# A change to a kernel

A Trainium2 kernel in raw Bass. Each change is traced through the code before it is run; then its result is given, and at the end why.

## The inputs

From the reference program:

~~~python
kernel_name = 'mk_gnn_preln_d2_gnn_r16_6fbc54'
~~~

The reference program's inputs, by name, type and shape:

~~~text
x: float32 [6250, 64]
src: int32 [200000]
dst: int32 [200000]
edge_attr_16: float32 [200000, 16]
L0_gnn_Wl1: float32 [64, 64]
L0_gnn_Wr1: float32 [64, 64]
L0_gnn_a1: float32 [4, 16]
L0_gnn_b1: float32 [64]
L0_gnn_Wl2: float32 [64, 64]
L0_gnn_Wr2: float32 [64, 64]
L0_gnn_a2: float32 [4, 16]
L0_gnn_b2: float32 [64]
L0_gnn_Wl3: float32 [64, 64]
L0_gnn_Wr3: float32 [64, 64]
L0_gnn_a3: float32 [4, 16]
L0_gnn_b3: float32 [64]
L1_gnn_W_edge: float32 [64, 16]
L1_gnn_b_edge: float32 [64]
L1_gnn_W1: float32 [64, 64]
L1_gnn_b1: float32 [64]
L1_gnn_gamma: float32 [64]
L1_gnn_beta: float32 [64]
L1_gnn_W2: float32 [64, 64]
L1_gnn_b2: float32 [64]
~~~

## The kernel

This version passes the check below. Parts that the changes do not touch are left out, as marked.

~~~python
from contextlib import ExitStack
import numpy as np
import concourse.bass as bass
from concourse import mybir
ALU = mybir.AluOpType
ACT = mybir.ActivationFunctionType
# ... lines 7 to 12 stand in the diff
N, C, H, O = 6250, 64, 4, 16
E, KE = 200000, 16
LAYERS = 3
G = 16
# ... lines 17 to 32 stand in the diff
HALF = HO // 2 + 1
V = H * HO
TW = C + H
WW = TW + C
ROW = V + H
# ... lines 38 to 44 left out
def build(nc, t):
    with ExitStack() as ctx:
        def sb(name, shape, dt=F32):
            return ctx.enter_context(nc.sbuf_tensor("sb_" + name, shape, dt))
        def sem(name):
            return ctx.enter_context(nc.semaphore(name))
        def two(name):
            return [sem(f"{name}{k}") for k in range(2)]
        xl_table = nc.dram_tensor("xl_table", (NB, TW), F32, kind="Internal").ap()
        xr_table = nc.dram_tensor("xr_table", (NB, C), F32, kind="Internal").ap()
        marks = nc.dram_tensor("marks", (EP + NB, C), F32, kind="Internal").ap()
        state_rows = nc.dram_tensor("state_rows", (EP + 1 + P, ROW), F32, kind="Internal").ap()
        agg_rows = nc.dram_tensor("agg_rows", (EP + 1 + P, C), F32, kind="Internal").ap()
# ... lines 58 to 72 stand in the diff
        ranks_i = sb("ranks_i", [P, 2, B], I32)
# ... lines 74 to 80 stand in the diff
        dst_before_i = wide[:, B * SR + J:B * SR + 2 * J].bitcast(I32)
# ... lines 82 to 102 stand in the diff
        w_gat = sb("w_gat", [C, LAYERS, WW])
        wa = sb("wa", [C, LAYERS, C])
# ... lines 105 to 137 left out
        xl = sb("xl", [P, 2, G, TW])
# ... lines 139 to 143 left out
        lr = sb("lr", [P, G, C])
        e_in = sb("e_in", [P, 2, H, G1])
# ... lines 146 to 156 stand in the diff
        v_heads = v_turn[:, 0:C, :].rearrange("p (o h) g -> p g h o", h=H)
        v_denom = v_turn[:, C:V, :]
        v_lin = v_in[:, 0:C, :]
        lin_run = s_run[:, 0:C, :]
        zT = wide[0:C, 0:NB]
        uT = wide[0:C, NB:2 * NB]
        pG = ctx.enter_context(nc.psum_tensor("pG", [P, 4, 512], F32))
        pT, pP = pG[:, 0:2, :], pG[:, 2:4, :]
        pB = ctx.enter_context(nc.psum_tensor("pB", [P, 2048], F32))
        xr = pB[:, 0:C * G].rearrange("p (c g) -> p c g", g=G)
        at = C * G
        f_flat = pB[:, at:at + HALF * H * G1]
        f_half = f_flat.rearrange("p (o h g) -> p o h g", h=H, g=G1)
        at += HALF * H * G1
        w_turn = pB[:, at:at + H * G].rearrange("p (h g) -> p h g", h=H)
        a_turn = pB[:, at + H * G:at + H * G + C]
        pE = pB[:, 0:1024]
        same_half = pB[:, C * G:C * G + C // 2 * G1]
# ... lines 175 to 178 left out
        s_zero, s_filled, s_wblk0 = sem("zeros_ready"), sem("tables_zeroed"), sem("w_blk_zeroed")
# ... lines 180 to 189 left out
        s_hT, s_hTc, s_pp, s_xlxr = sem("h_turned"), sem("hT_copied"), sem("xlxr_product"), sem("xlxr_copied")
        s_tab_l, s_tab_r = sem("xl_table_out"), sem("xr_table_out")
# ... lines 192 to 198 stand in the diff
        s_idx, s_mark, s_xl = two("idx_in"), two("mark_in"), two("xl_gathered")
        s_passed = sem("waits_passed")
# ... lines 201 to 208 stand in the diff
        s_rarg, s_rexp, s_rsc, s_rback = sem("run_args"), sem("run_exps"), sem("run_scans"), sem("run_carries_back")
# ... lines 210 to 222 left out
        def chain(eng, signal, base=0):
            count = [0]
            def done(ins):
                count[0] += 1
                ins.then_inc(signal, 1)
            def last():
                eng.wait_ge(signal, base + count[0])
            return done, last, count
        K_TURN, K_ENDS, K_NODE = 5, 11, 4 * GROUPS
        block = ctx.enter_context(nc.Block())
        @block.sync
        def _(sp):
# ... lines 235 to 269 left out
            for k in range(2):
                sp.dma_start(code[k], codes[k, :].partition_broadcast(P)).then_inc(s_code[k], 16)
# ... lines 272 to 278 stand in the diff
                             marks_runs[:, bass.ds(turn * (G * C), G * C)]).then_inc(s_mark[k], 16)
            def load_attr(turn, k):
                sp.dma_start(attr[:, k, :], t["attr_t"][bass.ds(turn, 1)].rearrange("a p q -> (a p) q")).then_inc(s_attr[k], 16)
# ... lines 282 to 288 stand in the diff
                    sp.wait_ge(s_xr, turn_all + 1)
# ... lines 290 to 317 stand in the diff
                    load_code(2 * i + (4 + k), k)
# ... lines 319 to 326 stand in the diff
                    for k in range(2):
                        attention_loads(l * TURNS + 2 * i + k, l * PAIRS + i, 2 * i + (2 + k), k, False, False)
# ... lines 329 to 340 stand in the diff
                    sp.wait_ge(s_pg[1], 2 * i + (LAYERS * TURNS + k + 1))
                    load_hot(2 * i + (2 + k), k)
# ... lines 343 to 351 left out
        def _(pool):
# ... lines 353 to 364 left out
            def turn_gathers(use, k, blocks):
                pool.wait_ge(s_used[k], use)
                pool.wait_ge(s_idx[k], (use + 1) * 16)
                pool.sem_inc(s_passed, 1)
                for j in blocks:
                    gather(xl[:, k, j, :], xl_table, idx[:, k, j:j + 1]).then_inc(s_xl[k], 16)
            with pool.Fori(0, LAYERS) as l:
# ... lines 372 to 388 left out
                pool.sem_inc(s_passed, 1)
                scatter(state_rows, mend_row[:, 0:1], mend[:, :]).then_inc(s_mended, 16)
                pool.wait_ge(s_mended, (l + 1) * 16)
                pool.sem_inc(s_passed, 1)
                for g in range(GROUPS):
                    for b in range(g * GB, (g + 1) * GB):
                        gather(node_rows[:, b, :], state_rows, last_edge[:, b:b + 1]).then_inc(s_nrow[g], 16)
# ... lines 396 to 402 stand in the diff
            pool.wait_ge(s_mend, LAYERS + 1)
# ... lines 404 to 413 left out
        def _(pe):
# ... lines 415 to 420 left out
            def pe_gather(copied, q, k):
                pe.wait_ge(s_rows[q], copied)
# ... lines 423 to 432 stand in the diff
                    pe.wait_ge(s_h, l * GROUPS + (g + 1))
                    pe.wait_ge(s_hTc, l * GROUPS + g)
                    pe.sem_inc(s_passed, 1)
                    for i in range(GB):
                        product = pe.transpose(place(pT, i)[0:C, :], h[:, g * GB + i, :], ident[:, :])
# ... lines 438 to 441 left out
                    for i in range(GB):
                        product = pe.matmul(product_place(i), hT[:, i, :], w_gat[:, bass.ds(l, 1), :].rearrange("c a w -> c (a w)"),
                                            start=True, stop=True)
                    product.then_inc(s_pp, 1)
                pe.wait_ge(s_parts, (l + 1) * GROUPS)
# ... lines 447 to 458 stand in the diff
                pe.transpose(pT[0:V, 0, 0:P], fin_s[:, :], ident[:, :])
                pe.transpose(pT[0:V, 0, P:2 * P], fin_m[:].rearrange("p o h -> p (o h)"), ident[:, :]).then_inc(s_finT, 1)
# ... lines 461 to 469 left out
            pe.sem_inc(s_passed, 1)
            with pe.Fori(0, PAIRS) as i:
                for k in range(2):
# ... lines 473 to 480 stand in the diff
                    for q in range(2):
                        product = pe.matmul(pE[:, q * 512:(q + 1) * 512], attr[:, k, q * P:(q + 1) * P], w_blk[:, :],
# ... lines 483 to 502 left out
            for g in range(GROUPS):
# ... lines 504 to 506 left out
                for i in range(GB):
                    b = g * GB + i
                    product = pe.matmul(pT[:, i // 4, (i % 4) * P:(i % 4) * P + C], zT[:, b * P:(b + 1) * P], w2t[:, :],
                                        start=True, stop=True)
                product.then_inc(s_o, 1)
        @block.scalar
        def _(act):
# ... lines 514 to 520 stand in the diff
                act.dma_start(table[ZERO_ROW + 1:ZERO_ROW + 1 + P, :], zeros[:, 0:width]).then_inc(s_filled, 16)
            with act.Fori(0, J * C // (B * C)) as i:
                act.dma_start(marks_runs[:, bass.ds(i * (B * C), B * C)], zeros[:, 0:B * C]).then_inc(s_filled, 16)
            act.wait_ge(s_std, 1)
            act.activation(stat[:, 2, :], stat[:, 1, :], ACT.Sqrt).then_inc(s_std, 1)
            def rows_copied(selected, used, q, k):
                act.wait_ge(s_sel[q], selected)
                act.wait_ge(s_used[k], used)
                lo, hi = SHARES[q]
                copy(xl[:, k, GD + lo:GD + hi, :], pG[:, lo:hi, 0:TW]).then_inc(s_rows[q], 1)
            def turn_masks(turn, k):
                copy(pick_turn[:, k], pick[:, :, bass.ds(turn * GE, GE)]).then_inc(s_mask, 1)
            def spread_same(scanned, turn):
                act.wait_ge(s_xr, scanned)
                copy(same_c[:, :, 1:G], same[:, bass.ds(turn, 1), 2:G1].to_broadcast([P, C, G - 1])).then_inc(s_same, 1)
            def spread_neg(turn):
                copy(neg_h[:, :, :], neg[:, bass.ds(turn, 1), :].to_broadcast([P, H, G1])).then_inc(s_e_carried, 1)
# ... lines 538 to 586 stand in the diff
                    copy(hT[:, 4:GB, :], pT[0:C, 1, 0:3 * P].rearrange("p (i q) -> p i q", i=3)).then_inc(s_hTc, 1)
                    act.wait_ge(s_pp, l * GROUPS + (g + 1))
                    for lo, both in ((0, pG[:, 2, 0:3 * WW]), (3, pG[:, 3, 0:3 * WW]), (6, pB[:, 0:WW])):
                        both = both.rearrange("p (i q) -> p i q", q=WW)
                        n = both.shape[1]
                        copy(XL[:, g * GB + lo:g * GB + lo + n, :], both[:, :, 0:TW])
                        ins = copy(XR[:, g * GB + lo:g * GB + lo + n, :], both[:, :, TW:WW])
                    ins.then_inc(s_xlxr, 1)
                act.wait_ge(s_masks, 1)
                act.wait_ge(s_start, l + 1)
                spread_same(l * TURNS, 0)
# ... lines 598 to 619 stand in the diff
                use = i + LAYERS * PAIRS
                turn = 2 * i + k
                turn_all = 2 * i + (k + LAYERS * TURNS)
                act.wait_ge(s_sel[0], turn_all)
# ... lines 624 to 645 stand in the diff
                copy(zT[:, (g * GB + 4) * P:(g + 1) * GB * P], pT[0:C, 1, 0:3 * P]).then_inc(s_zTc, 1)
                act.wait_ge(s_u, g + 1)
                for half, (lo, n) in enumerate(((0, 4), (4, 3))):
                    ins = act.activation(uT[:, (g * GB + lo) * P:(g * GB + lo + n) * P], pP[0:C, half, 0:n * P],
# ... lines 650 to 662 left out
        def _(dve):
            tt, ts, cp, red = dve.tensor_tensor, dve.tensor_scalar, dve.tensor_copy, dve.tensor_reduce
            def over(ap, n):
                return ap.unsqueeze(len(ap.shape)).to_broadcast(list(ap.shape) + [n])
# ... lines 667 to 669 left out
            def layernorm(dst, src, std_before, done, last):
# ... lines 671 to 676 left out
                ts(stat[:, 1, :], stat[:, 1, :], 1.0 / C, EPS, ALU.mult, ALU.add).then_inc(s_std, 1)
                dve.wait_ge(s_std, std_before + 2)
# ... lines 679 to 685 stand in the diff
            dve.memset(same[:, :, 0:1], 0.0)
# ... lines 687 to 770 left out
            done(tt(ranks_f[:, 3, :], ranks_f[:, 3, :], ranks_f[:, 1, :], ALU.subtract)); last()
            done(tt(ranks_f[:, 3, :], ranks_f[:, 3, :], ranks_f[:, 2, :], ALU.mult)); last()
            tt(first_edge[:, :], ranks_f[:, 1, :], ranks_f[:, 3, :], ALU.add).then_inc(s_index, 1)
# ... lines 774 to 785 stand in the diff
                dve.sem_inc(s_passed, 1)
                dve.wait_ge(s_pg[q], gathered)
                dve.sem_inc(s_passed, 1)
                lo, hi = SHARES[q]
                mask = [pick_turn[:, k, stage, lo:hi] for stage in range(3)]
                rows = pG[:, lo:hi, :]
                dve.copy_predicated(rows[:, :, 0:3 * TW], over(mask[0], 3 * TW), rows[:, :, 4 * TW:7 * TW]).then_inc(s_pick, 1)
                dve.wait_ge(s_pick, selects * 2 + 1)
                dve.sem_inc(s_passed, 1)
                dve.copy_predicated(rows[:, :, 0:2 * TW], over(mask[1], 2 * TW), rows[:, :, 2 * TW:4 * TW]).then_inc(s_pick, 1)
                dve.wait_ge(s_pick, selects * 2 + 2)
# ... lines 797 to 810 stand in the diff
                    dve.wait_ge(s_xr_carried, carried)
                dve.scalar_tensor_tensor(out=xr[:, :, 0], in0=xr_carry[:, :], scalar=same[:, turn, 1:2].rearrange("p a b -> p (a b)"), in1=mark[:, k, 0, :],
                                         op0=ALU.mult, op1=ALU.add).then_inc(s_xr_begun, 1)
                dve.wait_ge(s_xr_begun, turn_all + 1)
# ... lines 815 to 874 stand in the diff
                dve.wait_ge(s_xr_first, (l + 1) * 16)
                cp(xr_carry[:, :], xr_first[:, :]).then_inc(s_start, 1)
# ... lines 877 to 891 stand in the diff
            def run_ends(l):
                done, last, steps = chain(dve, s_ends, l * K_ENDS)
# ... lines 894 to 939 left out
            done, last, steps = chain(dve, s_pro, prologue_steps)
            done(tt(x[:], x[:], h[:], ALU.add)); last()
            layernorm(h[:], x[:], 2, done, last).then_inc(s_gin, 1)
            dve.wait_ge(s_gin, 1)
# ... lines 944 to 950 stand in the diff
            def linear_turn(i, k, first=False):
                turn = 2 * i + k
# ... lines 953 to 968 stand in the diff
                dve.sem_inc(s_used[k], 1)
                dve.sem_inc(s_ea_used, 1)
            linear_turn(0, 0, first=True)
            linear_turn(0, 1)
            with dve.Fori(1, PAIRS) as i:
                for k in range(2):
# ... lines 975 to 981 stand in the diff
            dve.tensor_tensor_scan(rs[0:C, 1:P + 1], cont[0:C, :], pT[0:C, 0, 0:P], 0.0, ALU.mult, ALU.add).then_inc(s_rsc, 1)
# ... lines 983 to 985 left out
            for g in range(GROUPS):
                sl = slice(g * GB, (g + 1) * GB)
# ... lines 988 to 1021 left out
    src = np.zeros(EP, np.int32)
# ... lines 1023 to 1061 left out
~~~

## The check

Each version is built for the chip and then run in the instruction-level simulator with its race detector on. The run must end, and the outputs must be finite and agree with the reference within bounds. A version can fail by a data race, a semaphore race, a deadlock, NaN or inf, wrong values, a read of memory that it has not written, or a refusal by the build. The simulator fills memory that was never written with NaN and refuses most reads of bytes that still belong to an earlier tile.

## Change 1, to the kernel above

~~~diff
--- before.py
+++ after.py
@@ -7,6 +7,7 @@
 AX = mybir.AxisListType
 F32 = mybir.dt.float32
 BF16 = mybir.dt.bfloat16
+F32R = mybir.dt.float32r
 I16 = mybir.dt.int16
 I32 = mybir.dt.int32
 P = 128
@@ -17,16 +18,17 @@
 J = 1568
 TURNS = J // G
 PAIRS = TURNS // 2
-SHARES = ((0, 2), (2, 3))
+SHARES = ((0, 2), (2, 4))
 GE = SHARES[-1][1]
 GD = G - GE
-GEL = (3, 3)
 EP = P * J
 B = 49
 NB = P * B
 GB = 7
 GROUPS = B // GB
 EC = GE * P
+HOT = GB * EC
+PARTS = 2
 ROUND = 1.5 * 2.0 ** 23
 G1 = G + 1
 HO = O + 1
@@ -58,15 +60,13 @@
         splitters = nc.dram_tensor("splitters", (SROWS,), I32, kind="Internal").ap()
         ranks = nc.dram_tensor("ranks", (1 + NB,), I32, kind="Internal").ap()
         codes = nc.dram_tensor("codes", (TURNS, EC), I16, kind="Internal").ap()
-        hots = nc.dram_tensor("hots", (TURNS, P, GB * EC), BF16, kind="Internal").ap()
+        hots = nc.dram_tensor("hots", (TURNS, P, HOT), F32, kind="Internal").ap()
         marks_runs = marks[0:EP, :].rearrange("(p j) c -> p (j c)", p=P)
         state_runs = state_rows[0:EP, :].rearrange("(p j) c -> p (j c)", p=P)
         agg_runs = agg_rows[0:EP, :].rearrange("(p j) c -> p (j c)", p=P)
         x = sb("x", [P, B, C])
         h = sb("h", [P, B, C])
-        XL = sb("XL", [P, B, TW])
         XR = sb("XR", [P, B, C])
-        node_rows = sb("node_rows", [P, B, ROW])
         recip = sb("recip", [P, B, H])
         stat = sb("stat", [P, 4, B])
         ranks_f = sb("ranks_f", [P, 4, B])
@@ -74,7 +74,16 @@
         search_row = sb("search_row", [P, B], I32)
         last_edge = sb("last_edge", [P, B], I32)
         first_edge = sb("first_edge", [P, B], I32)
-        wide = sb("wide", [P, 2 * NB + 256])
+        with ExitStack() as early:
+            hot_f = [early.enter_context(nc.sbuf_tensor(f"sb_hot_f{k}", [P, HOT], F32)) for k in range(2)]
+            wide = early.enter_context(nc.sbuf_tensor("sb_wide", [P, 2 * NB + 256], F32))
+        hot = [sb(f"hot{k}", [P, GB, EC], F32R) for k in range(2)]
+        hot_raw = [hot[k][:].rearrange("p m e -> p (m e)").bitcast(F32) for k in range(2)]
+        xl_parts = sb("xl_parts", [P, PARTS, B * TW], F32R)
+        xl_part = [xl_parts[:, k, :] for k in range(PARTS)]
+        sb("wide_rest", [P, 2 * NB + 256 - PARTS * B * TW])
+        node_rows = hot_f[0][:, 0:B * ROW].rearrange("p (b r) -> p b r", b=B)
+        XL = hot_f[1][:, 0:B * TW].rearrange("p (b r) -> p b r", b=B)
         searched = wide[:, 0:B * SR].rearrange("p (b r) -> p b r", b=B)
         searched_i = searched.bitcast(I32)
         dst_i = wide[:, B * SR:B * SR + J].bitcast(I32)
@@ -82,21 +91,19 @@
         split_s = sb("split_s", [P, SROWS // P], I32)
         split_all = XR[:].rearrange("p b c -> p (b c)")[:, 0:SROWS].bitcast(I32)
         split_hit = XR[:].rearrange("p b c -> p (b c)")[:, SROWS:2 * SROWS]
-        part_words = B * TW // 2
-        xl_part = [wide[:, k * part_words:(k + 1) * part_words].bitcast(BF16) for k in range(3)]
-        at = 3 * part_words
-        one_hot = [wide[:, at + k * GB * EC // 2:at + (k + 1) * GB * EC // 2].bitcast(BF16).rearrange("p (m e) -> p m e", m=GB)
-                   for k in range(2)]
-        at += GB * EC
+        at = PARTS * B * TW
+        staged = [wide[:, at + k * HOT // 2:at + (k + 1) * HOT // 2].bitcast(BF16).rearrange("p (m e) -> p m e", m=GB)
+                  for k in range(2)]
+        at += HOT
         code = [wide[:, at + k * EC // 2:at + (k + 1) * EC // 2].bitcast(I16) for k in range(2)]
         at += EC
-        left = wide[:, at:at + 2 * GB * TW].rearrange("p (a n) -> p a n", a=2)
-        at += 2 * GB * TW
+        left = wide[:, at:at + GB * TW]
+        at += GB * TW
         attr = wide[:, at:at + 4 * P].rearrange("p (k e) -> p k e", k=2)
+        assert at + 4 * P <= 2 * NB + 256
         ident = sb("ident", [P, P])
         node_no = sb("node_no", [P, B])
         code_no = sb("code_no", [P, GB])
-        src_r = sb("src_r", [P, 3, TURNS * GE])
         pick = sb("pick", [P, 3, TURNS * GE])
         pick_turn = sb("pick_turn", [P, 2, 3, GE], I32)
         run_no = sb("run_no", [P, 2])
@@ -146,11 +153,13 @@
         m_run = sb("m_run", [P, 2, H, G1])
         wf_arg = sb("wf_arg", [P, 2, H, G])
         v_in = sb("v_in", [P, V, G1])
+        v_g = sb("v_g", [P, G, C])
         s_run = sb("s_run", [P, V, G1])
         turn_out = sb("turn_out", [P, 2, G, ROW])
         pe_src = s[0:TURNS].rearrange("p g c -> p (g c)")[:, 0:EC].bitcast(I32)
         pe_tmp = s[0:TURNS].rearrange("p g c -> p (g c)")[:, EC:2 * EC]
         pe_code = lr[0:TURNS].rearrange("p g c -> p (g c)")[:, 0:EC // 2].bitcast(I16)
+        src_r = turn_out[:].rearrange("p k g r -> p (k g r)")[:, 0:3 * TURNS * GE].rearrange("p (a n) -> p a n", a=3)
         pe_src_r = lr[:].rearrange("p g c -> p (g c)")[:, EC:EC + TURNS * GE].bitcast(I32)
         src_r_flat = src_r[:, 0, :]
         v_turn = v_in[:, :, 1:G1]
@@ -192,7 +201,8 @@
         s_marked, s_xr_first = sem("marks_scattered"), sem("xr_first_in")
         s_start = sem("runs_started")
         s_src, s_code_cut, s_code_out = sem("pe_sources_in"), sem("codes_cut"), sem("codes_out")
-        s_code, s_hot, s_hot_out, s_hot_in = two("code_in"), two("one_hot_built"), two("one_hot_stored"), two("one_hot_in")
+        s_code, s_hot, s_wide = two("code_in"), two("one_hot_built"), two("one_hot_widened")
+        s_hot_out, s_hot_in = two("one_hot_stored"), two("one_hot_in")
         s_pg, s_sel, s_rows = two("pe_gathered"), two("rows_selected"), two("rows_copied")
         s_parts = sem("xl_parts_ready")
         s_part_steps, s_pick, s_mask = sem("dve_part_steps"), sem("dve_pick_steps"), sem("pick_masks_ready")
@@ -201,8 +211,8 @@
         s_xr_carried, s_xr_begun = sem("xr_carried"), sem("xr_begun")
         s_same, s_xrin, s_xr, s_added = sem("same_spread"), sem("xr_row_turned"), sem("xr_scanned"), sem("s_added")
         s_used = two("xl_used")
-        s_args, s_w, s_f = sem("softmax_args_ready"), sem("w_ready"), sem("f_ready")
-        s_e_carried, s_v_carried = sem("max_carried"), sem("sums_carried")
+        s_args, s_w, s_f, s_v = sem("softmax_args_ready"), sem("w_ready"), sem("f_ready"), sem("sums_inputs_ready")
+        s_e_carried = sem("max_carried")
         s_sums, s_out, s_stored = sem("sums_scanned"), sem("turn_out_ready"), two("turn_stored")
         s_turn = sem("dve_turn_steps")
         s_fin, s_finT = sem("run_ends_ready"), sem("run_ends_turned")
@@ -272,7 +282,6 @@
                 sp.dma_start(idx[:, k, :], t["src_edges"][:, k * G:(k + 1) * G]).then_inc(s_idx[k], 16)
             for k in range(2):
                 sp.wait_ge(s_hot[k], 1)
-                sp.dma_start(hots[k], one_hot[k].rearrange("p m e -> p (m e)")).then_inc(s_hot_out[k], 16)
                 sp.dma_start(code[k], codes[2 + k, :].partition_broadcast(P)).then_inc(s_code[k], 16)
             def load_mark(turn, k):
                 sp.dma_start(mark[:, k].rearrange("p g c -> p (g c)"),
@@ -282,7 +291,7 @@
             def load_idx(turn, k):
                 sp.dma_start(idx[:, k, :], t["src_edges"][:, bass.ds(turn * G, G)]).then_inc(s_idx[k], 16)
             def load_hot(turn, k):
-                sp.dma_start(one_hot[k].rearrange("p m e -> p (m e)"),
+                sp.dma_start(hot_raw[k],
                              hots[bass.ds(turn, 1)].rearrange("a p e -> (a p) e")).then_inc(s_hot_in[k], 16)
             def attention_loads(turn_all, use, ahead, k, fresh, last):
                 if not last:
@@ -290,28 +299,42 @@
                     load_mark(ahead, k)
                 sp.wait_ge(s_xl[k], (use + 1) * (16 * GD))
                 load_idx(ahead, k)
-                if fresh and not last:
-                    sp.wait_ge(s_hot[k], use + 2)
-                    sp.dma_start(hots[bass.ds(ahead, 1)].rearrange("a p e -> (a p) e"),
-                                 one_hot[k].rearrange("p m e -> p (m e)")).then_inc(s_hot_out[k], 16)
-                else:
+                if fresh:
+                    if not last:
+                        sp.wait_ge(s_wide[1], turn_all + 3)
+                        sp.sem_inc(s_passed, 1)
+                        store_hot(ahead, k)
+                elif not last:
                     sp.wait_ge(s_pg[1], turn_all + 1)
+                    sp.sem_inc(s_passed, 1)
                     load_hot(ahead, k)
+            def store_hot(turn, k):
+                sp.dma_start(hots[bass.ds(turn, 1)].rearrange("a p e -> (a p) e"), hot_raw[k]).then_inc(s_hot_out[k], 16)
             def load_code(turn, k):
                 sp.dma_start(code[k], codes[bass.ds(turn, 1), :].rearrange("a e -> (a e)").partition_broadcast(P)
                              ).then_inc(s_code[k], 16)
-            def tables_out(l):
+            def tables_out(l, fresh=False):
                 for g in range(GROUPS):
                     sl = slice(g * GB, (g + 1) * GB)
                     sp.wait_ge(s_xlxr, l * GROUPS + (g + 1))
                     sp.dma_start(xl_table.rearrange("(p b) c -> p b c", p=P)[:, sl, :], XL[:, sl, :]).then_inc(s_tab_l, 16)
                     sp.dma_start(xr_table.rearrange("(p b) c -> p b c", p=P)[:, sl, :], XR[:, sl, :]).then_inc(s_tab_r, 16)
+                if not fresh:
+                    load_hot(0, 0)
+                    sp.wait_ge(s_parts, (l + 1) * GROUPS)
+                    sp.sem_inc(s_passed, 1)
+                    sp.wait_ge(s_tab_l, (l + 1) * (16 * GROUPS))
+                    sp.sem_inc(s_passed, 1)
+                    load_hot(1, 1)
                 sp.wait_ge(s_marked, (l + 1) * (16 * B))
                 sp.sem_inc(s_passed, 1)
                 for k in range(2):
                     sp.dma_start(mark[:, k].rearrange("p g c -> p (g c)"),
                                  marks_runs[:, k * (G * C):(k + 1) * (G * C)]).then_inc(s_mark[k], 16)
-            tables_out(0)
+            tables_out(0, fresh=True)
+            for k in range(2):
+                sp.wait_ge(s_wide[1], k + 1)
+                store_hot(k, k)
             with sp.Fori(0, PAIRS - 2) as i:
                 for k in range(2):
                     attention_loads(2 * i + k, i, 2 * i + (2 + k), k, True, False)
@@ -319,8 +342,9 @@
             for k in range(2):
                 attention_loads(TURNS - 4 + k, PAIRS - 2, TURNS - 2 + k, k, True, False)
             for k in range(2):
+                attention_loads(TURNS - 2 + k, PAIRS - 1, k, k, True, True)
+            for k in range(2):
                 sp.wait_ge(s_hot_out[k], 16 * PAIRS)
-                attention_loads(TURNS - 2 + k, PAIRS - 1, k, k, True, True)
             with sp.Fori(1, LAYERS) as l:
                 tables_out(l)
                 with sp.Fori(0, PAIRS - 1) as i:
@@ -329,12 +353,16 @@
                 for k in range(2):
                     attention_loads(l * TURNS + (TURNS - 2 + k), l * PAIRS + (PAIRS - 1), k, k, False, True)
             sp.wait_ge(s_gin, 2)
-            sp.dma_start(xl_table.rearrange("(p b) c -> p (b c)", p=P), XL[:].rearrange("p b c -> p (b c)")).then_inc(s_tab_l, 16)
+            sp.dma_start(xl_table.rearrange("(p b) c -> p (b c)", p=P), XL.rearrange("p b c -> p (b c)")).then_inc(s_tab_l, 16)
             for k in range(2):
                 sp.dma_start(attr[:, k, :], t["attr_t"][k]).then_inc(s_attr[k], 16)
+            load_hot(0, 0)
+            sp.wait_ge(s_parts, (LAYERS + 1) * GROUPS)
+            sp.wait_ge(s_tab_l, 16 * (LAYERS * GROUPS + 1))
+            load_hot(1, 1)
             with sp.Fori(0, PAIRS - 1) as i:
                 for k in range(2):
-                    sp.wait_ge(s_xl[k], (i + 1) * (16 * (G - GEL[k])) + LAYERS * PAIRS * 16 * GD)
+                    sp.wait_ge(s_xl[k], (i + 1) * (16 * GD) + LAYERS * PAIRS * 16 * GD)
                     load_idx(2 * i + (2 + k), k)
                     sp.wait_ge(s_pg[0], 2 * i + (LAYERS * TURNS + k + 1))
                     sp.sem_inc(s_passed, 1)
@@ -396,7 +424,7 @@
             pool.wait_ge(s_tab_l, 16 * (LAYERS * GROUPS + 1))
             with pool.Fori(0, PAIRS) as i:
                 for k in range(2):
-                    turn_gathers(i + LAYERS * PAIRS, k, [j for j in range(G) if not GD <= j < GD + GEL[k]])
+                    turn_gathers(i + LAYERS * PAIRS, k, range(GD))
             pool.wait_ge(s_stored[0], (LAYERS + 1) * (16 * PAIRS))
             pool.wait_ge(s_stored[1], (LAYERS + 1) * (16 * PAIRS))
             gather(local[:, 0:C], agg_rows, run_row[:, 0:1]).then_inc(s_local, 16)
@@ -423,10 +451,10 @@
                 pe.sem_inc(s_passed, 1)
                 for a in range(*SHARES[q]):
                     for m in range(GB):
-                        for part in range(3):
-                            product = pe.matmul(pG[:, a, 0:GB * TW], one_hot[k][:, m, a * P:(a + 1) * P],
+                        for part in range(PARTS):
+                            product = pe.matmul(pG[:, a, 0:GB * TW], hot[k][:, m, a * P:(a + 1) * P],
                                                 xl_part[part][:, m * GB * TW:(m + 1) * GB * TW],
-                                                start=(m == 0 and part == 0), stop=(m == GB - 1 and part == 2))
+                                                start=(m == 0 and part == 0), stop=(m == GB - 1 and part == PARTS - 1))
                 product.then_inc(s_pg[q], 1)
             def attention_layer(l, first):
                 for g in range(GROUPS):
@@ -447,12 +475,13 @@
                 pe.sem_inc(s_passed, 1)
                 with pe.Fori(0, PAIRS) as i:
                     for k in range(2):
-                        if first:
-                            pe.wait_ge(s_hot[k], i + 1)
-                        else:
+                        if not first:
                             pe.wait_ge(s_hot_in[k], (l * PAIRS + i) * 16 - (PAIRS - 1) * 16)
-                        pe.sem_inc(s_passed, 1)
+                            pe.sem_inc(s_passed, 1)
                         for q in range(len(SHARES)):
+                            if first:
+                                pe.wait_ge(s_wide[q], 2 * i + (k + 1))
+                                pe.sem_inc(s_passed, 1)
                             pe_gather(l * TURNS + 2 * i + k, q, k)
                 pe.wait_ge(s_fin, l + 1)
                 pe.sem_inc(s_passed, 1)
@@ -473,8 +502,7 @@
                     pe.wait_ge(s_hot_in[k], i * 16 + ((LAYERS - 1) * PAIRS + 1) * 16)
                     pe.sem_inc(s_passed, 1)
                     pe_gather(2 * i + (LAYERS * TURNS + k), 0, k)
-                    if GEL[k] > 2:
-                        pe_gather(2 * i + (LAYERS * TURNS + k), 1, k)
+                    pe_gather(2 * i + (LAYERS * TURNS + k), 1, k)
                     pe.wait_ge(s_attr[k], (i + 1) * 16)
                     pe.wait_ge(s_ea_used, 2 * i + k)
                     pe.sem_inc(s_passed, 1)
@@ -514,7 +542,7 @@
             def copy(out, in_):
                 return act.activation(out, in_, ACT.Copy)
             act.wait_ge(s_zero, 1)
-            zeros = node_rows[:].rearrange("p b c -> p (b c)")
+            zeros = node_rows.rearrange("p b c -> p (b c)")
             for table in (state_rows, agg_rows):
                 width = table.shape[1]
                 act.dma_start(table[ZERO_ROW:ZERO_ROW + 1, :], zeros[0:1, 0:width]).then_inc(s_filled, 16)
@@ -538,49 +566,77 @@
             def turn_marks(marked, k):
                 act.wait_ge(s_mark[k], marked)
                 copy(xr[:, :, 1:G], mark[:, k, 1:G, :].rearrange("p g c -> p c g")).then_inc(s_xrin, 1)
-            def hand_out(all_done, stored, turn, k, attention):
+            def widen(built, used, k, stored=None):
+                act.wait_ge(s_hot[k], built)
+                if stored is not None:
+                    act.wait_ge(s_hot_out[k], stored)
+                for q, (lo, hi) in enumerate(SHARES):
+                    act.wait_ge(s_pg[q], used)
+                    act.sem_inc(s_passed, 1)
+                    copy(hot[k][:, :, lo * P:hi * P], staged[k][:, :, lo * P:hi * P]).then_inc(s_wide[q], 1)
+            def hand_out_max(stored, k):
+                act.wait_ge(s_stored[k], stored)
+                copy(turn_out[:, k, :, V:ROW], m_run[:, k, :, 1:G1].rearrange("p h g -> p g h"))
+            def hand_out(all_done, turn, k):
+                act.wait_ge(s_sums, all_done)
+                copy(turn_out[:, k, :, 0:V], s_run[:, :, 1:G1].rearrange("p v g -> p g v")).then_inc(s_out, 1)
+                act.wait_ge(s_out, all_done)
+                act.dma_start(state_runs[:, bass.ds(turn * (G * ROW), G * ROW)],
+                              turn_out[:, k].rearrange("p g r -> p (g r)")).then_inc(s_stored[k], 16)
+            def hand_out_linear(all_done, stored, turn, k):
                 act.wait_ge(s_sums, all_done)
                 act.wait_ge(s_stored[k], stored)
-                rows = turn_out[:, k].rearrange("p g r -> p (g r)")
-                if attention:
-                    copy(turn_out[:, k, :, V:ROW], m_run[:, k, :, 1:G1].rearrange("p h g -> p g h"))
-                    copy(turn_out[:, k, :, 0:V], s_run[:, :, 1:G1].rearrange("p v g -> p g v")).then_inc(s_out, 1)
-                    target = state_runs[:, bass.ds(turn * (G * ROW), G * ROW)]
-                else:
-                    rows = rows[:, 0:G * C]
-                    copy(rows.rearrange("p (g c) -> p g c", g=G), lin_run[:, :, 1:G1].rearrange("p c g -> p g c")).then_inc(s_out, 1)
-                    target = agg_runs[:, bass.ds(turn * (G * C), G * C)]
+                rows = turn_out[:, k].rearrange("p g r -> p (g r)")[:, 0:G * C]
+                copy(rows.rearrange("p (g c) -> p g c", g=G), lin_run[:, :, 1:G1].rearrange("p c g -> p g c")).then_inc(s_out, 1)
                 act.wait_ge(s_out, all_done)
-                act.dma_start(target, rows).then_inc(s_stored[k], 16)
-            def attention_turn(l, i, k, first=False, last=False):
+                act.dma_start(agg_runs[:, bass.ds(turn * (G * C), G * C)], rows).then_inc(s_stored[k], 16)
+            def sums_factors():
+                act.activation(v_denom, wf_arg[:, 0], ACT.Exp)
+                return act.activation(f_half[:, :, :, 1:G1], wf_arg[:, 1].unsqueeze(1).to_broadcast([P, HALF, H, G]), ACT.Exp)
+            def sums_carry():
+                copy(v_in[:, :, 0:1], s_run[:, :, G:G1])
+            def attention_turn(l, i, k, first=False, second=False, last=False, fresh=False):
                 use = l * PAIRS + i
                 turn = 2 * i + k
                 turn_all = l * TURNS + 2 * i + k
-                if not last:
-                    spread_same(turn_all + 1, turn + 1)
-                rows_copied(turn_all + 1, use, 1, k)
                 if not first:
-                    hand_out(turn_all, (use + k - 1) * 16, turn - 1, 1 - k, True)
+                    act.wait_ge(s_sums, l * TURNS + (2 * i + (k - 1)))
+                    act.wait_ge(s_used[1 - k], use + k)
+                    act.wait_ge(s_args, turn_all)
+                    if not second:
+                        hand_out_max((use - 1) * 16, k)
+                        sums_carry()
+                    sums_factors().then_inc(s_f, 1)
+                    copy(v_turn[:, 0:C, :].rearrange("p c g -> p g c"), v_g[:].rearrange("p g (h o) -> p g o h", h=H)).then_inc(s_v, 1)
                 if not last:
                     act.wait_ge(s_added, turn_all + 1)
                     copy(xr_carry[:, :].unsqueeze(2), xr[:, :, G - 1:G]).then_inc(s_xr_carried, 1)
-                if not first:
-                    copy(v_in[:, :, 0:1], s_run[:, :, G:G1]).then_inc(s_v_carried, 1)
-                if not last:
                     act.wait_ge(s_xr_carried, l * (TURNS - 1) + turn + 1)
                     act.sem_inc(s_passed, 1)
                     turn_marks((use + k + 1) * 16, 1 - k)
-                act.wait_ge(s_sums, turn_all)
+                    turn_masks(turn + 1, 1 - k)
+                else:
+                    hand_out(l * TURNS + (2 * i + (k - 1)), turn - 2, k)
+                    act.wait_ge(s_sums, turn_all)
+                    sums_carry()
                 act.wait_ge(s_args, turn_all + 1)
-                act.activation(w_turn, wf_arg[:, 0], ACT.Exp)
-                act.activation(f_half[:, :, :, 1:G1], wf_arg[:, 1].unsqueeze(1).to_broadcast([P, HALF, H, G]), ACT.Exp).then_inc(s_w, 1)
-                act.activation(v_denom, wf_arg[:, 0], ACT.Exp).then_inc(s_f, 1)
-                if not last:
+                act.activation(w_turn, wf_arg[:, 0], ACT.Exp).then_inc(s_w, 1)
+                if last:
+                    sums_factors().then_inc(s_v, 1)
+                    act.wait_ge(s_v, turn_all + 1)
+                    act.sem_inc(s_f, 1)
+                else:
+                    spread_same(turn_all + 1, turn + 1)
+                    rows_copied(turn_all + 2, use + k, 0, 1 - k)
                     copy(e_in[:, 0, :, 0:1], m_run[:, k, :, G:G1])
                     spread_neg(turn + 1)
-                    turn_masks(turn + 1, 1 - k)
-                    rows_copied(turn_all + 2, use + k, 0, 1 - k)
-            def attention_layer(l):
+                if not first and not second and not last:
+                    hand_out(l * TURNS + (2 * i + (k - 1)), turn - 2, k)
+                if not last:
+                    if fresh:
+                        widen(i + 2, turn_all + 1, k, stored=(i + 1) * 16)
+                    rows_copied(turn_all + 2, use + k, 1, 1 - k)
+            def attention_layer(l, fresh):
                 for g in range(GROUPS):
                     act.wait_ge(s_hT, l * GROUPS + (g + 1))
                     copy(hT[:, 0:4, :], pT[0:C, 0, :].rearrange("p (i q) -> p i q", i=4))
@@ -598,22 +654,33 @@
                 spread_neg(0)
                 turn_masks(0, 0)
                 turn_marks((l * PAIRS + 1) * 16, 0)
-                rows_copied(l * TURNS + 1, l * PAIRS, 0, 0)
-                attention_turn(l, 0, 0, first=True)
-                attention_turn(l, 0, 1)
+                if fresh:
+                    act.wait_ge(s_filled, 16 * (4 + J // B))
+                    widen(1, 0, 0)
+                    act.wait_ge(s_parts, GROUPS)
+                    act.wait_ge(s_tab_l, 16 * GROUPS)
+                    widen(1, 0, 1)
+                for q in range(len(SHARES)):
+                    rows_copied(l * TURNS + 1, l * PAIRS, q, 0)
+                attention_turn(l, 0, 0, first=True, fresh=fresh)
+                attention_turn(l, 0, 1, second=True, fresh=fresh)
                 with act.Fori(1, PAIRS - 1) as i:
                     for k in range(2):
-                        attention_turn(l, i, k)
+                        attention_turn(l, i, k, fresh=fresh)
                 attention_turn(l, PAIRS - 1, 0)
                 attention_turn(l, PAIRS - 1, 1, last=True)
-                hand_out((l + 1) * TURNS, (l + 1) * (16 * PAIRS) - 16, TURNS - 1, 1, True)
+                hand_out_max((l + 1) * (16 * PAIRS) - 32, 0)
+                hand_out((l + 1) * TURNS - 1, TURNS - 2, 0)
+                hand_out_max((l + 1) * (16 * PAIRS) - 32 + 16, 1)
+                hand_out((l + 1) * TURNS, TURNS - 1, 1)
                 act.wait_ge(s_rarg, l + 1)
                 act.activation(rf[0:V, :], ra[0:V, 0, :], ACT.Exp)
                 act.activation(rt[0:V, :], ra[0:V, 1, :], ACT.Exp).then_inc(s_rexp, 1)
                 act.wait_ge(s_marg, l + 1)
                 act.activation(mw[:, :, :], mw[:, :, :], ACT.Exp).then_inc(s_mexp, 1)
-            with act.Fori(0, LAYERS) as l:
-                attention_layer(l)
+            attention_layer(0, True)
+            with act.Fori(1, LAYERS) as l:
+                attention_layer(l, False)
             act.wait_ge(s_std, 3)
             act.activation(stat[:, 2, :], stat[:, 1, :], ACT.Sqrt).then_inc(s_std, 1)
             def linear_turn(i, k, first=False):
@@ -624,22 +691,21 @@
                 act.wait_ge(s_sel[1], turn_all)
                 turn_masks(turn, k)
                 rows_copied(turn_all + 1, use, 0, k)
-                if GEL[k] > 2:
-                    rows_copied(turn_all + 1, use, 1, k)
+                rows_copied(turn_all + 1, use, 1, k)
                 act.wait_ge(s_sums, turn_all)
                 copy(same_half.rearrange("p (c g) -> p c g", g=G1), same[:, bass.ds(turn, 1), :].to_broadcast([P, C // 2, G1]))
                 copy(v_lin[:, :, 0:1], lin_run[:, :, G:G1]).then_inc(s_same, 1)
                 act.wait_ge(s_lin, turn + 1)
                 act.activation(v_lin[:, :, 1:G1], s[:].rearrange("p g c -> p c g"), ACT.Relu).then_inc(s_lin_relu, 1)
                 if not first:
-                    hand_out(turn_all, (use + k - 1) * 16, turn - 1, 1 - k, False)
+                    hand_out_linear(turn_all, (use + k - 1) * 16, turn - 1, 1 - k)
             act.wait_ge(s_gin, 4)
             linear_turn(0, 0, first=True)
             linear_turn(0, 1)
             with act.Fori(1, PAIRS) as i:
                 for k in range(2):
                     linear_turn(i, k)
-            hand_out((LAYERS + 1) * TURNS, (LAYERS + 1) * (16 * PAIRS) - 16, TURNS - 1, 1, False)
+            hand_out_linear((LAYERS + 1) * TURNS, (LAYERS + 1) * (16 * PAIRS) - 16, TURNS - 1, 1)
             for g in range(GROUPS):
                 act.wait_ge(s_zT, g + 1)
                 copy(zT[:, g * GB * P:(g * GB + 4) * P], pT[0:C, 0, :])
@@ -679,7 +745,7 @@
                 done(dve.reciprocal(stat[:, 3, :], stat[:, 2, :])); last()
                 return dve.scalar_tensor_tensor(out=dst, in0=centred, scalar=0.0, in1=over(stat[:, 3, :], C),
                                                 op0=ALU.max, op1=ALU.mult)
-            dve.memset(node_rows[:], 0.0).then_inc(s_zero, 1)
+            dve.memset(node_rows, 0.0).then_inc(s_zero, 1)
             dve.memset(w_blk[:], 0.0).then_inc(s_wblk0, 1)
             dve.memset(f_flat, 0.0)
             dve.memset(same_c[:, :, 0:1], 0.0)
@@ -774,12 +840,13 @@
             dve.wait_ge(s_index, 1)
             dve.sem_inc(s_masks, 1)
             flat3 = "p a b -> p (a b)"
-            def build_one_hot(built, k):
+            def build_one_hot(built, k, widened=None):
                 dve.wait_ge(s_code[k], (built + 1) * 16)
-                dve.wait_ge(s_hot_out[k], built * 16)
+                if widened is not None:
+                    dve.wait_ge(s_wide[1], widened)
                 dve.sem_inc(s_passed, 1)
                 for m in range(GB):
-                    ins = ts(one_hot[k][:, m, :], code[k], code_no[:, m:m + 1], None, ALU.is_equal)
+                    ins = ts(staged[k][:, m, :], code[k], code_no[:, m:m + 1], None, ALU.is_equal)
                 ins.then_inc(s_hot[k], 1)
             def select_rows(gathered, masked, selects, k, q):
                 dve.wait_ge(s_mask, masked)
@@ -797,14 +864,12 @@
                 dve.sem_inc(s_passed, 1)
                 dve.copy_predicated(rows[:, :, 0:TW], over(mask[2], TW), rows[:, :, TW:2 * TW]).then_inc(s_sel[q], 1)
             def cut_parts(g, base):
-                done, last, steps = chain(dve, s_part_steps, base + g * 4)
+                done, last, steps = chain(dve, s_part_steps, base + g * 2)
                 src = XL[:, g * GB:(g + 1) * GB, :].rearrange("p b c -> p (b c)")
                 sl = slice(g * GB * TW, (g + 1) * GB * TW)
                 done(cp(xl_part[0][:, sl], src)); last()
-                done(tt(left[:, 0, :], src, xl_part[0][:, sl], ALU.subtract)); last()
-                done(cp(xl_part[1][:, sl], left[:, 0, :])); last()
-                done(tt(left[:, 1, :], left[:, 0, :], xl_part[1][:, sl], ALU.subtract)); last()
-                cp(xl_part[2][:, sl], left[:, 1, :]).then_inc(s_parts, 1)
+                done(tt(left, src, xl_part[0][:, sl].bitcast(F32), ALU.subtract)); last()
+                cp(xl_part[1][:, sl], left).then_inc(s_parts, 1)
             def scan_xr(turn_all, turn, k, carried):
                 dve.wait_ge(s_xrin, turn_all + 1)
                 if carried is not None:
@@ -815,60 +880,66 @@
                 dve.wait_ge(s_same, turn_all + 1)
                 xr_flat = xr.rearrange(flat3)
                 dve.tensor_tensor_scan(xr_flat, same_c[:].rearrange(flat3), xr_flat, 0.0, ALU.mult, ALU.add).then_inc(s_xr, 1)
-            def scan_sums(turn_all, carried, attention=True, used=None, k=0):
-                if attention:
-                    dve.wait_ge(s_used[k], used)
-                    dve.wait_ge(s_f, turn_all + 1)
-                    if carried is not None:
-                        dve.wait_ge(s_v_carried, carried)
-                    factors, cuts = f_flat, ((0, HALF * H), (HALF * H, V))
-                else:
-                    factors, cuts = same_half, ((0, C // 2), (C // 2, C))
+            def scan_sums(turn_all, factors, halves):
                 dve.wait_ge(s_out, turn_all)
-                for lo, hi in cuts:
+                for lo, hi in halves:
                     n = (hi - lo) * G1
                     ins = dve.tensor_tensor_scan(s_run[:, lo:hi, :].rearrange(flat3), factors[:, 0:n],
                                                  v_in[:, lo:hi, :].rearrange(flat3), 0.0, ALU.mult, ALU.add)
                 ins.then_inc(s_sums, 1)
-            def attention_turn(l, i, k, first=False, second=False, last_turn=False, build=False):
+            def attention_sums(turn_all):
+                dve.wait_ge(s_v, turn_all + 1)
+                scan_sums(turn_all, f_flat, ((0, HALF * H), (HALF * H, V)))
+            def linear_sums(turn_all):
+                scan_sums(turn_all, same_half, ((0, C // 2), (C // 2, C)))
+            def attention_turn(l, i, k, first=False, last_turn=False, build=False):
                 use = l * PAIRS + i
                 turn = 2 * i + k
                 turn_all = l * TURNS + 2 * i + k
                 before = l * TURNS + (2 * i + (k - 1))
-                carried = None if second else l * (TURNS - 1) + (2 * i + (k - 1))
                 done, last, steps = chain(dve, s_turn, turn_all * K_TURN)
-                select_rows(turn_all + 1, turn_all + 1, turn_all * 2 + 1, k, 1)
-                if not first:
-                    scan_sums(before, carried, used=use + k, k=1 - k)
-                if build:
-                    build_one_hot(i + 1, k)
                 dve.wait_ge(s_xr, turn_all + 1)
                 for q in range(len(SHARES)):
                     dve.wait_ge(s_rows[q], turn_all + 1)
                 dve.wait_ge(s_xl[k], (use + 1) * (16 * GD))
                 tt(s[:], xl[:, k, :, 0:C], xr.rearrange("p c g -> p g c"), ALU.add).then_inc(s_added, 1)
                 dve.wait_ge(s_added, turn_all + 1)
+                dve.wait_ge(s_f, turn_all)
                 done(dve.scalar_tensor_tensor(out=lr[:], in0=s[:], scalar=0.0, in1=blocks(a_turn, G), op0=ALU.max, op1=ALU.mult)); last()
                 e_turn = e_in[:, 0, :, 1:G1]
                 done(red(e_turn.rearrange("p h g -> p g h"), lr[:].rearrange("p g (h o) -> p g h o", h=H), AX.X, ALU.add)); last()
+                if last_turn:
+                    attention_sums(before)
                 done(tt(e_turn, e_turn, xl[:, k, :, C:TW].rearrange("p g h -> p h g"), ALU.add)); last()
                 dve.wait_ge(s_e_carried, turn_all + 1)
                 done(dve.tensor_tensor_scan(m_run[:, k].rearrange(flat3), neg_h[:].rearrange(flat3), e_in[:, 0].rearrange(flat3),
                                             0.0, ALU.add, ALU.max)); last()
                 done(tt(e_in[:, 1, :, 1:G1], m_run[:, k, :, 0:G], neg_h[:, :, 1:G1], ALU.add)); last()
                 tt(wf_arg[:], e_in[:, :, :, 1:G1], blocks(m_run[:, k, :, 1:G1], 2), ALU.subtract).then_inc(s_args, 1)
-                if not last_turn:
+                xl_heads = xl[:, k, :, 0:C].rearrange("p g (h o) -> p g h o", h=H)
+                weights = over(w_turn.rearrange("p h g -> p g h"), O)
+                if last_turn:
+                    dve.wait_ge(s_v, turn_all + 1)
+                    dve.wait_ge(s_sums, turn_all)
+                    tt(v_heads, xl_heads, weights, ALU.mult).then_inc(s_used[k], 1)
+                    dve.wait_ge(s_used[k], use + 1)
+                    attention_sums(turn_all)
+                else:
+                    select_rows(turn_all + 2, turn_all + 2, turn_all * 2 + 2, 1 - k, 0)
+                    dve.wait_ge(s_w, turn_all + 1)
+                    dve.wait_ge(s_v, turn_all)
+                    tt(v_g[:].rearrange("p g (h o) -> p g h o", h=H), xl_heads, weights, ALU.mult).then_inc(s_used[k], 1)
+                    if build:
+                        build_one_hot(i + 1, k, turn_all + 1)
                     scan_xr(turn_all + 1, bass.ds(turn + 1, 1), 1 - k, l * (TURNS - 1) + turn + 1)
-                    select_rows(turn_all + 2, turn_all + 2, turn_all * 2 + 2, 1 - k, 0)
-                dve.wait_ge(s_w, turn_all + 1)
-                dve.wait_ge(s_sums, turn_all)
-                tt(v_heads, xl[:, k, :, 0:C].rearrange("p g (h o) -> p g h o", h=H), over(w_turn.rearrange("p h g -> p g h"), O),
-                   ALU.mult).then_inc(s_used[k], 1)
+                    select_rows(turn_all + 2, turn_all + 2, turn_all * 2 + 3, 1 - k, 1)
+                    if not first:
+                        attention_sums(before)
                 assert steps[0] == K_TURN, steps[0]
             def attention_layer(l, build):
                 for g in range(GROUPS):
                     dve.wait_ge(s_xlxr, l * GROUPS + (g + 1))
-                    cut_parts(g, l * (4 * GROUPS))
+                    cut_parts(g, l * (2 * GROUPS))
                 ts(a_turn, a_all[:, bass.ds(l * C, C)], 1.0 - SLOPE, None, ALU.mult)
                 dve.memset(e_in[:, 0, :, 0:1], NEG)
                 dve.memset(v_in[:, :, 0:1], 0.0)
@@ -877,15 +948,15 @@
                 dve.wait_ge(s_start, l + 1)
                 dve.sem_inc(s_passed, 1)
                 scan_xr(l * TURNS, slice(0, 1), 0, None)
-                select_rows(l * TURNS + 1, l * TURNS + 1, l * (2 * TURNS), 0, 0)
+                for q in range(len(SHARES)):
+                    select_rows(l * TURNS + 1, l * TURNS + 1, l * (2 * TURNS) + q, 0, q)
                 attention_turn(l, 0, 0, first=True, build=build)
-                attention_turn(l, 0, 1, second=True, build=build)
+                attention_turn(l, 0, 1, build=build)
                 with dve.Fori(1, PAIRS - 1) as i:
                     for k in range(2):
                         attention_turn(l, i, k, build=build)
                 attention_turn(l, PAIRS - 1, 0)
                 attention_turn(l, PAIRS - 1, 1, last_turn=True)
-                scan_sums(l * TURNS + (TURNS - 1), (l + 1) * (TURNS - 1), used=(l + 1) * PAIRS, k=1)
                 dve.wait_ge(s_sums, (l + 1) * TURNS)
                 dve.sem_inc(s_passed, 1)
                 run_ends(l)
@@ -944,7 +1015,7 @@
             tt(XL[:, :, 0:C], h[:], blocks(be_all[:, :], B), ALU.add).then_inc(s_gin, 1)
             dve.wait_ge(s_gin, 2)
             for g in range(GROUPS):
-                cut_parts(g, LAYERS * 4 * GROUPS)
+                cut_parts(g, LAYERS * 2 * GROUPS)
             tt(x[:], x[:], blocks(b2_all[:, :], B), ALU.add).then_inc(s_gin, 1)
             dve.memset(s_run[:], 0.0).then_inc(s_gin, 1)
             dve.wait_ge(s_gin, 4)
@@ -953,16 +1024,14 @@
                 turn_all = 2 * i + (k + LAYERS * TURNS)
                 selects = 4 * i + (2 * k + 2 * LAYERS * TURNS)
                 select_rows(turn_all + 1, turn_all + 1, selects, k, 0)
-                if GEL[k] > 2:
-                    select_rows(turn_all + 1, turn_all + 1, selects + 1, k, 1)
+                select_rows(turn_all + 1, turn_all + 1, selects + 1, k, 1)
                 if not first:
                     dve.wait_ge(s_lin_relu, turn)
                     dve.wait_ge(s_same, turn_all)
-                    scan_sums(2 * i + (LAYERS * TURNS + k - 1), None, attention=False)
+                    linear_sums(2 * i + (LAYERS * TURNS + k - 1))
                 dve.wait_ge(s_rows[0], turn_all + 1)
-                if GEL[k] > 2:
-                    dve.wait_ge(s_rows[1], turn_all + 1)
-                dve.wait_ge(s_xl[k], (i + 1) * (16 * (G - GEL[k])) + LAYERS * PAIRS * 16 * GD)
+                dve.wait_ge(s_rows[1], turn_all + 1)
+                dve.wait_ge(s_xl[k], (i + 1) * (16 * GD) + LAYERS * PAIRS * 16 * GD)
                 dve.wait_ge(s_ea[k], i + 1)
                 tt(s[:], xl[:, k, :, 0:C], pE.rearrange("p (g c) -> p g c", g=G), ALU.add).then_inc(s_lin, 1)
                 dve.wait_ge(s_lin, turn + 1)
@@ -975,7 +1044,7 @@
                     linear_turn(i, k)
             dve.wait_ge(s_lin_relu, TURNS)
             dve.wait_ge(s_same, (LAYERS + 1) * TURNS)
-            scan_sums((LAYERS + 1) * TURNS - 1, None, attention=False)
+            linear_sums((LAYERS + 1) * TURNS - 1)
             dve.wait_ge(s_sums, (LAYERS + 1) * TURNS)
             cp(fin_s[:, 0:C], lin_run[:, :, G]).then_inc(s_fin, 1)
             dve.wait_ge(s_finT, LAYERS + 1)
~~~

### Trace

1. The diff, in order.
- Constants: `SHARES=((0,2),(2,4))`, so GE=4, GD=12, EC=512, HOT=3584, PARTS=2. `GEL` goes.
- `hots` becomes F32. `node_rows` and `XL` move onto `hot_f[0]` and `hot_f[1]`, whose bytes are reused by `hot[0]` and `hot[1]` (F32R). `wide` overlaps `xl_parts` and `wide_rest`; `staged`, `code`, `left` and `attr` are cut again. `src_r` moves into `turn_out`, and `v_g` is new.
- Semaphores: `s_wide`, `s_v` are new, `s_v_carried` goes.
- sync: `store_hot`, `load_hot` in `tables_out`, and the `s_hot_out` wait moved below the last loads. pool: 12 gathers in every linear turn. PE: two parts, and `s_wide` waits in layer 0.
- scalar: `widen`; `hand_out` split into `hand_out_max` and `hand_out`, the latter two turns late; a new tail. vector: `attention_turn` reordered, sums a turn late, `cut_parts` with two parts.

2. Layout. `hot_f` twice plus `wide` is 3584·2+12800=19968 words. `hot` twice, `xl_parts` (2·49·68=6664) and `wide_rest` (6136) also make 19968. `node_rows` takes 49·72=3528 and `XL` 3332, both at most 3584. Inside `wide`: 6664, +3584=10248, +512=10760, +476=11236, +512=11748, at most 12800. The pieces line up.

3. Is `hot` written before PE reads it? In layer 0, `widen(1,0,0)` and `widen(1,0,1)` bring each `s_wide[q]` to 2, and turn t adds one, to t+3. PE turn t waits t+1. In layer 1, `tables_out` loads each buffer once, so PE's first wait, (98/2−49+1)·16=16, is met by that load. The linear wait at i=0 is (2·49+1)·16, after two layers of 49 loads each plus one. Closed.

4. Does overwriting `XL` through `hot[1]` hit a reader? The first widening waits `s_parts` GROUPS and `s_tab_l` 16·GROUPS; later loads have the same waits. `hot[0]` waits `s_filled` in layer 0, all `s_xlxr` in layers 1 and 2 and `s_gin` in the linear part, after h was made from `node_rows`. Those readers are covered. In the linear part `XL` columns C:TW hold old one-hot data, finite, and only columns 0:C are used.

5. Can layer 0 lock up? Turn 0: vector computes s, raises `s_added`; scalar makes carry, marks, masks, then w after `s_args`. Vector selects share 0, multiplies, builds with `s_wide[1]`≥1, scans xr, selects share 1. Scalar's `widen(2,1,0,stored=16)` needs `s_hot[0]`=2, `s_pg`=1 and the store of turn 0, which sync issues at `s_wide[1]`≥1. Nothing loops back. Turn 1: scalar raises `s_f` and `s_v` to 1, vector runs `attention_sums(0)`. A middle turn t needs `s_out`≥t−1, supplied by the hand-out of t−2. Closed.

6. PSUM. `f_half` and `w_turn` and `a_turn` share bank 3 of pB (1024..1764). Scalar writes f after `s_used` and `s_sums`, and vector reads `a_turn` only after `s_f`≥turn_all. `xr` lies in banks 0 and 1. Share 1 now covers pG banks 2 and 3, while share 0 keeps 0 and 1. No pair is open.

7. `turn_out` reuse inside the loop. At turn t=2i+k, `hand_out_max((use - 1) * 16, k)` begins the rows of turn t−2. Stores already issued on buffer k in this layer are for turns k, k+2, ..., t−4: that is i−1. The wait is for l·49+i−1 stores. At i=1 it is 0 stores, at i=2 one. Exact, so the loop is safe.

8. The tail. Layer 0, PAIRS=49, TURNS=98. Turn 96 (k=0, i=48) runs `hand_out(..., turn - 2, k)`, storing turn 94 from `turn_out[:, 0]`. This is the 48th store on `s_stored[0]`, reaching 768. Turn 97 (k=1) waits on `s_stored[1]` only and stores turn 95. Then comes `hand_out_max((l + 1) * (16 * PAIRS) - 32, 0)`, waiting for 784−32=752, which is 47 stores. Does anything order store 48 before the overwrite? The earlier scalar wait on `s_stored[0]`, at turn 96, is (48−1)·16=752 too. `hand_out` waits only on `s_sums` and `s_out`, both engine counts.

9. So `copy(turn_out[:, 0, :, V:ROW], ...)`, then the copy into `0:V`, write bytes that the DMA for turn 94 may still be reading. The Trainium skill's DMA page says that only the full completion count shows a DMA finished; issue on scalar's queue is no such proof. Buffer 1 waits 752+16=768, its exact 48 stores, so the shortfall is on buffer 0 alone. Pool's full wait on `s_stored` comes later and does not hold scalar. The same happens in each layer.

10. A second place: the last `store_hot` on buffer 0 in layer 0 reads `hot_raw[0]`. `widen` only ever waits for (PAIRS−1)·16, and the sole visible wait for 16·PAIRS is sync's, now after the last `attention_loads`. Pool's gather into `node_rows`, the same bytes, shows no wait on it; pool lines 372 to 388 are left out. The last store of `hot[1]` stands likewise against scalar's next `XL` copies.

11. Weighing. Counts, space, operands and progress hold. The missing 16 in step 8 leaves a DMA read and a scalar write of `turn_out[:, 0]` unordered on every schedule, with step 10 a likely companion. A race report at the end of layer 0 is the expected outcome.

Verdict before the run: it fails with a data race (chance of passing: 8 in 100).

### Result

The version failed with a data race.

~~~text
RaceCondition: Single-core race (core 0)
WRITE(sb_turn_out) without proper synchronization with prior op READ(sb_turn_out) that updates turn_stored0 to 768, but this WRITE only waited on turn_stored0 >= 752. The prior op is SDMA packets on HWDGE queue of Activation (qActDynamicHW) engines 0,1,2,3,4,5,6,7,8,9,10,11,12,13,14,15 (#130 on engine 0).
Prior Instruction I-2613 : ACT DMACopy wait:S[turn_out_ready]>=95 out=[dt.float32@state_rows_set+108288:[[112896, 128], [1, 1152]]] in=[dt.float32@sb_turn_out_set:[[2304, 128], [1, 1152]]] queue=qActDynamicHW mode=Copy oob_is_err=True cce_op=AluOpType.bypass single_packet=False ant_dge_precooked=True  update:S[turn_stored0]+=16
Current Instruction I-2639 : ACT Activation wait:S[turn_stored0]>=752 out=[dt.float32@sb_turn_out_set+68:[[2304, 128], [72, 16], [1, 4]]] in=[dt.float32@sb_m_run_set+1:[[136, 128], [1, 16], [17, 4]], 0, 1, 0] func=ActivationFunctionType.Copy 
~~~

## Trying a fix

Step 8 found it: I-2613 stores turn 94 and brings `turn_stored0` to 768, while the tail copy I-2639 waited for 752. The `- 32` must be `- 16`. Step 10's likely companion needs a full `s_hot_out` wait on both buffers before pool gathers into `node_rows`.

~~~diff
--- before.py
+++ after.py
@@ -418,4 +418,7 @@
                 scatter(state_rows, mend_row[:, 0:1], mend[:, :]).then_inc(s_mended, 16)
                 pool.wait_ge(s_mended, (l + 1) * 16)
+                for k in range(2):
+                    pool.sem_inc(s_passed, 1)
+                    pool.wait_ge(s_hot_out[k], 16 * PAIRS)
                 pool.sem_inc(s_passed, 1)
                 for g in range(GROUPS):
@@ -670,5 +673,5 @@
                 attention_turn(l, PAIRS - 1, 0)
                 attention_turn(l, PAIRS - 1, 1, last=True)
-                hand_out_max((l + 1) * (16 * PAIRS) - 32, 0)
+                hand_out_max((l + 1) * (16 * PAIRS) - 16, 0)
                 hand_out((l + 1) * TURNS - 1, TURNS - 2, 0)
                 hand_out_max((l + 1) * (16 * PAIRS) - 32 + 16, 1)
~~~

The tail now waits for 768, the exact 48 stores of buffer 0. Pool waits for all 49 hot stores per buffer; sync issues these without needing the node gathers, so no cycle forms, and later layers find the count already met. The gathers carry that order through vector and PE to scalar's `XL` copies. The remaining risk is a fault in the reused `hot_f` or `wide` bytes, or in lines left out, that the early stop hid. Chance of passing: 72 in 100.

The patched version read memory that it had not written, or went out of bounds.

~~~text
RuntimeError: Attempt to read data for sbuf tensor sb_hot_f1 (id: 17) accessed memory that's potentially conflicting with
  - sb_hot1 (line 50, 
~~~

### A second try, on top of the first

The first race is no longer reported, and another fault that it hid shows. The message, cut after `sb_hot1 (line 50,`, names a read of `sb_hot_f1` bytes that belong to `sb_hot1`. `XL` is a view of `hot_f[1]`. Each attention layer rewrites all TW=68 columns, but the linear part writes only `XL[:, :, 0:C]`, 64 of them. Then sync stores the whole of `XL` to `xl_table`, and `cut_parts` reads whole groups. Columns 64 to 67 still hold what `load_hot` last wrote through `hot_raw[1]`. Moving `XL` onto `hot_f[1]` set this off; step 4 called the data finite, but the read is refused. A repair can write those four columns before `s_gin` reaches 2. A memset ahead of the add serves both readers and keeps the layout.

~~~diff
--- before.py
+++ after.py
@@ -1016,4 +1016,5 @@
             layernorm(h[:], x[:], 2, done, last).then_inc(s_gin, 1)
             dve.wait_ge(s_gin, 1)
+            dve.memset(XL[:, :, C:TW], 0.0)
             tt(XL[:, :, 0:C], h[:], blocks(be_all[:, :], B), ALU.add).then_inc(s_gin, 1)
             dve.wait_ge(s_gin, 2)
~~~

All 3332 words of `XL` are now written as `XL` before sync and `cut_parts` read them. The memset touches other columns than the add, and both readers wait for `s_gin` of 2, raised by the later vector instruction. No count changes, and linear turns use only columns 0 to C of the gathered rows. The remaining risk is a refused read in the left-out end of the kernel, or a race that only the linear part meets. Chance of passing: 80 in 100.

The patched version passed the check.

The passing run confirms both the 768 wait and the write of the four `XL` columns; it was not made on a chip. The patch cures both faults and keeps the change. On a chip the four leftover columns would be finite one-hot data that the linear turns do not use, so the memset answers the check's rule and changes no value that is used. No run tested the `s_hot_out` waits alone, and they rest on left-out pool and vector lines. "on both buffers" asks more of pool than `node_rows` needs: those bytes are buffer 0's, and buffer 1's last store concerns scalar's `XL` copies.

## Why change 1 failed

The deciding rule is the Trainium skill's DMA page: only the full completion count shows that a DMA has finished, and issue on scalar's queue does not. Before the change the tail reused only buffer 1, with `(l + 1) * (16 * PAIRS) - 16`, which counts every earlier store on it.

The second fault falls under the check's own rule: most reads are refused while their bytes still belong to an earlier tile, whatever their value. Before, `XL` was a tensor of its own, so columns C:TW kept the last layer's values.

The first ordering is missing on a chip too, so the stored rows of turn 94 could take turn 96's maxima. Turn 97's work lies between the two, so damage is possible rather than certain (not run).

The trace in hindsight. The forecast of a data race was right, and step 8 decided it.

Step 4 closed the `XL` columns C:TW by value alone; its "only columns 0:C are used" passes over sync's store of the whole of `XL` and the reads in `cut_parts`. The first try's run refused a read there, and the patched version, which zeroes them first, passes.

Step 6 is inexact where it says "share bank 3 of pB (1024..1764)". HALF is 17//2+1=9, so f takes 9·4·17=612 and w and a take 64 each, ending at 1764 as stated. Counting `xr` as banks 0 and 1, f starts in bank 2 and runs into bank 3, where w and a lie. No conclusion depends on it.

Step 10's second pair, the last store of `hot[1]` against scalar's next `XL` copies, is likely open, but no message named it. The patched version waits for both buffers' `s_hot_out` in pool, so it does not have that gap; whether the check would have reported it is not run.

To carry over. When a store from a double buffer is postponed by some turns, count at the loop's tail the stores already issued per buffer, and compare each reuse wait with that full count, separately for each buffer. When a tensor moves onto bytes that another one also uses, check that each phase writes every column that it later reads; finite leftovers do not make the read legal.
